# A change to a kernel

A Trainium2 kernel in raw Bass. Each change is traced through the code before it is run; then its result is given, and at the end why.

## The inputs

The reference program's inputs, by name, type and shape:

~~~text
x: float32 [6250, 64]
src: int32 [200000]
dst: int32 [200000]
edge_attr_16: float32 [200000, 16]
edge_weight: float32 [200000]
edge_weight_n2: float32 [200000]
L0_gnn_W1n: float32 [64, 128]
L0_gnn_b1n: float32 [128]
L0_gnn_W1r: float32 [64, 128]
L0_gnn_Wl1: float32 [64, 128]
L0_gnn_bl1: float32 [128]
L0_gnn_W2n: float32 [128, 64]
L0_gnn_b2n: float32 [64]
L0_gnn_W2r: float32 [128, 64]
L0_gnn_Wl2: float32 [128, 64]
L0_gnn_bl2: float32 [64]
L2_gnn_W: float32 [64, 64]
L2_gnn_b: float32 [64]
L2_gnn_deg_coeff: float32 [2]
L2_gnn_coeff_param: float32 [3]
L2_gnn_scale_param: float32 [1]
L3_gnn_W: float32 [64, 64]
L3_gnn_w_att: float32 [1, 144]
L3_gnn_bias: float32 [64]
~~~

## The kernel

This version passes the check below. Parts that the changes do not touch are left out, as marked.

~~~python
from contextlib import ExitStack
import numpy as np
import concourse.bass as bass
from concourse import mybir
F32 = mybir.dt.float32
I32 = mybir.dt.int32
I16 = mybir.dt.int16
BF16 = mybir.dt.bfloat16
ALU = mybir.AluOpType
ACT = mybir.ActivationFunctionType
AX = mybir.AxisListType.X
P = 128
N = 6250
E = 200000
D = 64
NB = 49
NP = P * NB
LASTN = N - (NB - 1) * P
C = 1563
LASTE = E - (P - 1) * C
EP = P * C
ZROW = EP
K = 48
W = 66
NT = 4
TR = NP + P
# ... lines 27 to 32 stand in the diff
FORCE = 0.5
class Queue:
    def __init__(self, sem):
        self.sem, self.count, self.items = sem, 0, []
    def op(self, make, *tokens):
        self.count += 1
        self.items.append((make, tokens, self.sem, 1))
        return self.sem, self.count
    def raw(self, make, *tokens):
        self.items.append((make, tokens, None, 0))
    def dma(self, make, slot, *tokens):
        slot[1] += 16
        self.items.append((make, tokens, slot[0], 16))
        return slot[0], slot[1]
# ... lines 47 to 56 left out
class Section:
    def __init__(self, name, sem):
        self.name, self.new, self.slots = name, sem, []
        self.sp, self.act, self.pool, self.pe, self.dve = (Queue(sem(f"{name}_{n}")) for n in ("sp", "act", "pool", "pe", "dve"))
        self.all = (self.sp, self.act, self.pool, self.pe, self.dve)
    def slot(self, name):
        self.slots.append([self.new(f"{self.name}_{name}"), 0])
        return self.slots[-1]
# ... lines 65 to 74 left out
def gnn_kernel(nc, x, src, dst, eattr, ew, ew2, W1n, b1n, W1r, Wl1, bl1, W2n, b2n, W2r, Wl2, bl2,
               W2g, b2g, dcoef, cpar, spar, W3, watt, bias3, out):
    with ExitStack() as ctx:
# ... lines 78 to 81 left out
        def dram(name, shape, dt=F32):
            return nc.dram_tensor(name, shape, dt, kind="Internal").ap()
# ... lines 84 to 86 left out
        AXD = dram("AXD", (EP + NP, 1))
        T2 = dram("T2", (NP, D))
        T3 = dram("T3", (NP, D))
        T4 = dram("T4", (NP, W))
        T5 = dram("T5", (NP, W))
        SRT = dram("SRT", (C, P), I16)
# ... lines 93 to 100 stand in the diff
            if start is not None:
                uoff[0] = start
            uoff[0] += n
            assert uoff[0] <= 22000
            return U[:, uoff[0] - n:uoff[0]]
        srci = sb("srci", [P, C], I32)
        dsti = sb("dsti", [P, C], I32)
        dstf = sb("dstf", [P, C])
        cont = sb("cont", [P, C])
        base = sb("base", [P, C])
        ea = sb("ea", [P, C])
        E3 = sb("E3", [P, NC, BF])
        X = sb("X", [P, NB, D])
        A = sb("A", [P, NB, W])
        T = sb("T", [P, NB, W])
        ident = sb("ident", [P, P])
# ... lines 117 to 119 left out
        iotaf = sb("iotaf", [P, P])
        iotab = sb("iotab", [P, P], BF16)
        iotap = sb("iotap", [P, 1])
        WmT = sb("WmT", [P, P])
        Wp = sb("Wp", [P, P])
        Wst = sb("Wst", [P, P])
        W2c = sb("W2c", [P, P])
        wtmp = sb("wtmp", [P, P])
        bias1 = sb("bias1", [P, 2])
        bias1s = sb("bias1s", [P, 1])
        brow = sb("brow", [P, 3, D])
# ... lines 131 to 133 left out
        sc = sb("sc", [P, 48])
        deg = sb("deg", [P, NB])
        rdeg = sb("rdeg", [P, NB])
        dis = sb("dis", [P, NB])
        nod = sb("nod", [P, 8, NB])
# ... lines 139 to 142 left out
        flag = sb("flag", [1, 4], I32)
        carry = sb("carry", [P, 2, W])
        inc = sb("inc", [P, W])
        edge = sb("edge", [P, 8, NB])
        idx2 = sb("idx2", [P, 2, K], I32)
        catT = sb("catT", [P, 2, P])
        hT = sb("hT", [P, 2, P])
        small = sb("small", [P, P])
        small2 = sb("small2", [P, P])
        trf = sb("trf", [P, 1])
        spare = sb("spare", [P, NB])
        onesf = sb("onesf", [P, P])
        ps = [ctx.enter_context(nc.psum_tensor(f"ps{i}", [P, 512], F32)) for i in range(8)]
# ... lines 156 to 162 stand in the diff
            return [v for v in t if v]
        def node_rows(dr):
            return dr.rearrange("(b p) f -> p b f", p=P)
        def scan_block(dve, ring, b, i, width, d0, init, tok, d0tok=()):
            k0, n = BLOCKS[b]
# ... lines 168 to 172 left out
        def layernorm(S, *tok):
            act, dve = S.act, S.dve
            l1 = dve.op(lambda e: e.tensor_reduce(nod[:, 0, :], X[:, :, :], AX, ALU.add), *tok)
            l2 = dve.op(lambda e: e.tensor_scalar(nod[:, 0, :], nod[:, 0, :], 1.0 / D, None, ALU.mult), l1)
            l3 = dve.op(lambda e: e.tensor_tensor(X[:, :, :], X[:, :, :], bc(nod[:, 0, :].unsqueeze(2), g3), ALU.subtract), l2)
            l4 = dve.op(lambda e: e.tensor_tensor(T[:, :, 0:D], X[:, :, :], X[:, :, :], ALU.mult), l3)
            l5 = dve.op(lambda e: e.tensor_reduce(nod[:, 1, :], T[:, :, 0:D], AX, ALU.add), l4)
            l6 = dve.op(lambda e: e.tensor_scalar(nod[:, 1, :], nod[:, 1, :], 1.0 / D, 1e-5, ALU.mult, ALU.add), l5)
# ... lines 181 to 186 stand in the diff
            for b in range(NB):
                i = b % 2
                c3 = pe.op(lambda e, b=b, i=i: e.transpose(ps[i][0:D, 0:P], X[:, b, :], ident[:, :]), f0[i])
                f0[i] = c4 = act.op(lambda e, i=i: e.activation(catT[0:D, i, :], ps[i][0:D, 0:P], ACT.Copy), c3, f1[i])
                f1[i] = c5 = pe.op(lambda e, i=i: e.matmul(ps[2 + i][:, 0:D], catT[0:D, i, :], wt[:, :], start=True, stop=True), c4, f2[i])
                f2[i] = evac(b, ps[2 + i][:, 0:D], c5)
            return f2[(NB - 1) % 2]
        def sage(S, Rres, done, busy):
            act, pe, dve = S.act, S.pe, S.dve
            cat = [small, small2]
            f = {(n, i): [done, *busy] for n in ("cat", "p0", "catT", "p2", "hT", "p6") for i in range(2)}
            for b in range(NB):
                i = b % 2
                c1 = dve.op(lambda e, b=b, i=i: e.tensor_copy(cat[i][:, 0:D], A[:, b, 0:D]), *f["cat", i])
                c2 = dve.op(lambda e, b=b, i=i: e.tensor_copy(cat[i][:, D:P], X[:, b, :]))
                c3 = pe.op(lambda e, i=i: e.transpose(ps[i][:, 0:P], cat[i][:, :], ident[:, :]), c2, *f["p0", i])
                f["cat", i] = [c3]
                c4 = dve.op(lambda e, i=i: e.tensor_copy(catT[:, i, :], ps[i][:, 0:P]), c3, *f["catT", i])
                f["p0", i] = [c4]
                c5 = pe.op(lambda e, i=i: e.matmul(ps[2 + i][:, 0:P], Wst[:, :], catT[:, i, :], start=True, stop=True), c4, *f["p2", i])
                f["catT", i] = [c5]
                c6 = act.op(lambda e, i=i: e.activation(hT[:, i, :], ps[2 + i][:, 0:P], ACT.Relu, bias=bias1s[:, :]), c5, *f["hT", i])
                f["p2", i] = [c6]
                c7 = pe.op(lambda e, i=i: e.matmul(ps[6 + i][:, 0:P], hT[:, i, :], W2c[:, :], start=True, stop=True), c6, *f["p6", i])
                f["hT", i] = [c7]
                dve.op(lambda e, b=b, i=i: e.tensor_copy(T[:, b, 0:D], ps[6 + i][:, 0:D]), c7)
                c9 = dve.op(lambda e, b=b, i=i: e.tensor_tensor(Rres[:, b, :], ps[6 + i][:, D:P], brow[:, 0, :], ALU.add), c7)
                f["p6", i] = [c9]
            return c9
        def head(S):
# ... lines 217 to 228 left out
            load_edges(sp, dsti[:, :], dst, t_dpad)
            Wt1, Wt2 = Aflat[:, 0:C], Tflat[:, 0:C]
            load_edges(sp, Wt1, ew, t_z1)
            t_ld = load_edges(sp, Wt2, ew2, t_z2)
            sp.dma(lambda e: e.dma_start(X[:, 0:NB - 1, :], node_rows(x[0:(NB - 1) * P, :])), s_ldx)
# ... lines 234 to 239 stand in the diff
            lw(Wst[0:D, :], W1n)
            lw(Wst[D:P, :], W1r)
            lw(wtmp[D:P, :], Wl1)
            lw(W2c[:, 0:D], W2n)
            lw(W2c[:, D:P], W2r)
# ... lines 245 to 263 left out
            pool.op(lambda e: e.iota(spare[:, :], pattern=[[P, NB]], base=EP, channel_multiplier=1, **imp))
            pool.op(lambda e: e.iota(trf[:, :], pattern=[[0, 1]], base=NP, channel_multiplier=1, **imp))
            for m, cmp, fill, cm, st, o in ((ident, ALU.not_equal, 1.0, 1, -1, o0), (trilo, ALU.is_gt, 0.0, 1, -1, o1),
                                            (triup, ALU.is_gt, 0.0, -1, 1, o2), (triin, ALU.is_ge, 0.0, -1, 1, o4)):
                t_cst = pool.op(lambda e, m=m, cmp=cmp, fill=fill, cm=cm, st=st: e.affine_select(
# ... lines 269 to 274 stand in the diff
            t_slot0 = act.dma(lambda e: e.dma_start(slotv, E3[:, :, :].rearrange("p c f -> p (c f)")), S.slot("slot0"), e1, e2)
            zt = region(1600, 20400)
            t_zt = dve.op(lambda e: e.memset(zt, 0.0))
            act.dma(lambda e: e.dma_start(S66[ZROW:ZROW + 1, :], zt[0:1, 0:W]), s_zero, t_zt)
            t_zero = act.dma(lambda e: e.dma_start(AXD[0:EP, :].rearrange("(p k) f -> p (k f)", p=P), zt[:, 0:C]), s_zero, t_zt)
# ... lines 280 to 287 left out
            b4 = act.op(lambda e: e.activation(sc[:, 13:14], sc[:, 13:14], ACT.Ln, bias=1.0), b3)
            b5 = dve.op(lambda e: e.scalar_tensor_tensor(sc[:, 14:15], sc[:, 5:6], 0.0, sc[:, 13:14], ALU.max, ALU.add), b4)
            b6 = dve.op(lambda e: e.tensor_tensor(sc[:, 15:16], sc[:, 14:15], sc[:, 12:13], ALU.mult), b5, a4)
            t_sc = dve.op(lambda e: e.tensor_scalar(sc[:, 16:19], sc[:, 8:11], sc[:, 15:16], None, ALU.mult), b6)
            c1 = dve.op(lambda e: e.tensor_scalar(Wt2, Wt2, sc[:, 0:1], sc[:, 1:2], ALU.mult, ALU.add), t_ld, t_lw)
# ... lines 293 to 301 stand in the diff
            t2 = dve.op(lambda e: e.tensor_scalar(it[2], srci[:, :], 127, None, ALU.bitwise_and))
# ... lines 303 to 310 stand in the diff
            t6 = dve.op(lambda e: e.tensor_scalar(rank, dhi, dhi[:, C - 1:C], None, ALU.is_equal))
            lc = nod[:, 0, :]
            prev = [t6, t6]
            for j in range(NB):
                u = (junk0, junk1)[j % 2]
# ... lines 316 to 322 left out
            t_off = dve.op(lambda e: e.tensor_copy(off, ps[6][:, 0:NB]), m2)
            oh, cum, cp = (oh0, oh1), (cum0, cum1), [None, None]
            for j in range(NB):
                i = j % 2
                to = pool.op(lambda e, i=i, j=j: e.tensor_scalar(oh[i], shi, float(j), None, ALU.is_equal), d1, *some(cp[i]))
# ... lines 328 to 355 stand in the diff
            d1 = dve.op(lambda e: e.tensor_scalar(WmT[:, :], ps[7][:, 0:P], dstf[:, C - 1:C], None, ALU.is_equal), m1)
# ... lines 357 to 363 stand in the diff
            dve.op(lambda e: e.tensor_copy(iDst0[:, :], dsti[:, 0:1]))
            HB = 8
            ohl = junk0[:, 0:1024].bitcast(BF16).rearrange("p (a k j) -> p a k j", a=2, k=HB)
            ohh = junk1[:, 0:400].bitcast(BF16).rearrange("p (a k j) -> p a k j", a=2, k=HB)
            used = [t_pos, t_pos]
            for g in range((C + HB - 1) // HB):
                q, c0 = g % 2, g * HB
# ... lines 371 to 377 stand in the diff
                for k in range(m):
                    tp = pe.op(lambda e, q=q, k=k, c=c0 + k: e.matmul(
                        ps[4][:, 0:NB], ohl[:, q, k, :], ohh[:, q, k, 0:NB], start=(c == 0), stop=(c == C - 1)), td)
                used[q] = tp
            h1 = dve.op(lambda e: e.tensor_copy(deg[:, :], ps[4][:, 0:NB]), tp)
# ... lines 383 to 389 left out
            i3 = dve.op(lambda e: e.tensor_scalar(nod[:, 5, :], deg[:, :], 0.5, None, ALU.is_ge), h1)
            i4 = dve.op(lambda e: e.tensor_scalar(nod[:, 6, :], nod[:, 3, :], float(-1 - ZROW), None, ALU.add), h6)
            i5 = dve.op(lambda e: e.tensor_tensor(nod[:, 6, :], nod[:, 6, :], nod[:, 5, :], ALU.mult), i4, i3)
            dve.op(lambda e: e.tensor_scalar(iEnd[:, :], nod[:, 6, :], float(ZROW), None, ALU.add), i5)
            j1 = dve.op(lambda e: e.tensor_tensor(nod[:, 7, :], nod[:, 4, :], spare[:, :], ALU.subtract), i2)
# ... lines 395 to 401 stand in the diff
            eab = [r.rearrange("p (k f) -> p k f", f=16) for r in (oh0[:, 0:768], oh1[:, 0:768])]
            s_ea = [S.slot("ea0"), S.slot("ea1")]
            z_ea = [dve.op(lambda e, i=i: e.memset(eab[i], 0.0), t_pos) for i in range(2)]
            for b, (k0, n) in enumerate(BLOCKS):
                i = b % 2
                te = act.dma(lambda e, i=i, k0=k0, n=n: e.dma_start(
# ... lines 408 to 410 left out
                if nl:
                    te = act.dma(lambda e, i=i, k0=k0, nl=nl: e.dma_start(
                        eab[i][P - 1:P, 0:nl, :],
                        eattr[(P - 1) * C + k0:(P - 1) * C + k0 + nl, :].rearrange("(p k) f -> p k f", p=1)),
                        s_ea[i], z_ea[i])
# ... lines 416 to 423 stand in the diff
            Z = region(6144)
            s_g = [S.slot(f"g{i}") for i in range(5)]
            s_st = [S.slot(f"st{i}") for i in range(5)]
            s_n, s_zero, s_tr, s_tb = S.slot("n"), S.slot("zero"), S.slot("tr"), S.slot("tb")
            zt = ring[:, 4, :, :].rearrange("p k f -> p (k f)")
# ... lines 429 to 461 left out
            def sum_pass(table, tabtok):
# ... lines 463 to 478 left out
                ta = pool.dma(lambda e: e.indirect_dma_start(
                    out=S64, out_offset=ADDR(ap=iFirst[:, 0:1], axis=0), in_=inc[:, 0:D], in_offset=None,
                    compute_op=ALU.add), s_n, tc, t_zero, *done)
                for bb in range(NB):
                    t = pool.dma(lambda e, bb=bb: e.indirect_dma_start(
# ... lines 484 to 493 stand in the diff
            n1 = dve.op(lambda e: e.tensor_tensor(A[:, :, 0:D], A[:, :, 0:D], bc(rdeg[:, :].unsqueeze(2), g3), ALU.mult), t_agg)
            n2 = dve.op(lambda e: e.tensor_tensor(A[:, :, 0:D], A[:, :, 0:D], Rres, ALU.add), n1)
            n3 = dve.op(lambda e: e.tensor_tensor(X[:, :, :], X[:, :, :], A[:, :, 0:D], ALU.add), n2, t_t2)
            n4 = layernorm(S, n3)
# ... lines 498 to 500 left out
            n1 = dve.op(lambda e: e.tensor_tensor(A[:, :, 0:D], A[:, :, 0:D], bc(dis[:, :].unsqueeze(2), g3), ALU.mult), t_agg)
            n3 = dve.op(lambda e: e.tensor_tensor(X[:, :, :], X[:, :, :], A[:, :, 0:D], ALU.add), n1, t_t3)
            n4 = layernorm(S, n3)
            z66 = dve.op(lambda e: e.memset(T[:, :, D:W], 0.0), n4)
            t_p = project(S, Wg, n4, lambda b, pa, t: dve.op(
# ... lines 506 to 624 left out
            for t in range(NT):
                tl = sp.dma(lambda e, t=t: e.dma_start(A[:, :, 0:D], node_rows(ACC[t][0:NP, :])), s_al, last_sc[t], dn)
                dn = dve.op(lambda e: e.tensor_tensor(X[:, :, :], X[:, :, :], A[:, :, 0:D], ALU.add), tl, q4)
            layernorm(S, dn, t_g)
        def fast(S):
            sp, act, pool, pe, dve = S.all
            s_tb = S.slot("tb")
# ... lines 632 to 715 stand in the diff
                            Xs[:, j, :, :].rearrange("p s f -> p (s f)"), start=(j == 0), stop=(j == NB - 1)),
                            tl, t_xs, *some(acc[i % 2]))
# ... lines 718 to 728 stand in the diff
            n1 = dve.op(lambda e: e.tensor_tensor(A[:, :, 0:D], A[:, :, 0:D], bc(dis[:, :].unsqueeze(2), g3), ALU.mult), t)
            n3 = dve.op(lambda e: e.tensor_tensor(X[:, :, :], X[:, :, :], A[:, :, 0:D], ALU.add), n1)
            n4 = layernorm(S, n3)
            t_p = project(S, Wg, n4, lambda b, pa, t: dve.op(
                lambda e: e.tensor_tensor(T[:, b, 0:D], pa, brow[:, 1, :], ALU.add), t))
            q1 = dve.op(lambda e: e.tensor_tensor(A[:, :, 0:D], T[:, :, 0:D], T[:, :, 0:D], ALU.mult), t_p)
            q2 = dve.op(lambda e: e.tensor_reduce(nod[:, 1, :], A[:, :, 0:D], AX, ALU.add), q1)
            q3 = act.op(lambda e: e.activation(T[:, :, D], nod[:, 1, :], ACT.Sqrt), q2)
            q4 = dve.op(lambda e: e.scalar_tensor_tensor(X[:, :, :], T[:, :, 0:D], sc[:, 18:19], X[:, :, :], ALU.mult, ALU.add), q2)
            G = 7
# ... lines 739 to 752 stand in the diff
            abank = [None] * 2
            scal = {}
# ... lines 755 to 776 stand in the diff
                cbank[h] = act.op(lambda e: e.activation(
                    W_, ps[h][:, 0:65 * G].rearrange("p (k f) -> p k f", f=65), ACT.Copy), tc, *some(wfree[j % 2]))
                got[n] = (cbank[h], tr)
            def products(n):
                h, j, i0 = n % 2, n // NQ, G * (n % NQ)
# ... lines 782 to 788 left out
            def coefficient(j, *tok):
                a, b_, c_, d_ = (edge[:, x_ + j % 2, :] for x_ in (0, 2, 4, 6))
                v1 = dve.op(lambda e: e.tensor_scalar(a, a, 1e-8, None, ALU.max), *tok)
                v2 = dve.op(lambda e: e.reciprocal(c_, a), v1)
                v3 = dve.op(lambda e: e.tensor_tensor(b_, b_, c_, ALU.mult), v2)
# ... lines 794 to 807 stand in the diff
                for k in range(G):
                    s_, i = G * (m % 3) + k, G * (m % NQ) + k
                    cfree[s_] = tp = pe.op(lambda e, s_=s_, i=i: e.matmul(
                        ps[4 + j % 2][:, 0:D], co[:, s_, :], Wc[:, j % 2, i, 0:D], start=(i == 0), stop=(i == NB - 1)),
# ... lines 812 to 818 left out
            hot, got, wt, done = {}, {}, {}, {}
# ... lines 820 to 839 left out
        def tail(S):
# ... lines 841 to 870 left out
            t_ai = dve.op(lambda e: e.tensor_tensor(ea[:, :], ea[:, :], ail[:, :], ALU.add), t_ai)
            free, done = [()] * 5, [None] * 5
            prev = None
            for b, (k0, n) in enumerate(BLOCKS):
                i = b % 5
                tg = gather_block(b, i, T5, W, *free[i], *([t_t5] if b == 0 else []))
                R = ring[:, i, 0:n, :]
# ... lines 878 to 925 left out
            for bb in range(NB):
                t = pool.dma(lambda e, bb=bb: e.indirect_dma_start(
                    out=A[:, bb, :], out_offset=None, in_=S66,
                    in_offset=ADDR(ap=iEnd[:, bb:bb + 1], axis=0)), s_n, ta, q4)
            n1 = dve.op(lambda e: e.tensor_scalar(nod[:, 1, :], A[:, :, D], 1e-16, None, ALU.add), t)
            n2 = dve.op(lambda e: e.reciprocal(nod[:, 2, :], nod[:, 1, :]), n1)
            n3 = dve.op(lambda e: e.tensor_tensor(A[:, :, 0:D], A[:, :, 0:D], bc(nod[:, 2, :].unsqueeze(2), g3), ALU.mult), n2)
            n4 = dve.op(lambda e: e.tensor_tensor(A[:, :, 0:D], A[:, :, 0:D], bc(brow[:, 2, :].unsqueeze(1), g3), ALU.add), n3)
            n5 = dve.op(lambda e: e.tensor_tensor(X[:, :, :], X[:, :, :], A[:, :, 0:D], ALU.add), n4)
            n6 = layernorm(S, n5, t_t5)
# ... lines 936 to 942 stand in the diff
        met = [sem("met_head"), sem("met_layers"), sem("met_end")]
        block = ctx.enter_context(nc.Block())
        def program(eng, n):
            H.run(eng, H.all[n], met[0])
# ... lines 947 to 974 left out
def kernel(**inputs):
# ... lines 976 to 979 left out
    for name in _INS:
        a = np.ascontiguousarray(inputs[name])
        arrays[f"in_{name}_dram"] = a
        args.append(nc.dram_tensor(f"in_{name}_dram", a.shape, mybir.dt.from_np(a.dtype), kind="ExternalInput").ap())
    args.append(nc.dram_tensor("out_0_dram", (N, D), F32, kind="ExternalOutput").ap())
# ... lines 985 to 987 left out
~~~

## The check

Each version is built for the chip and then run in the instruction-level simulator with its race detector on. The run must end, and the outputs must be finite and agree with the reference within bounds. A version can fail by a data race, a semaphore race, a deadlock, NaN or inf, wrong values, a read of memory that it has not written, or a refusal by the build. The simulator fills memory that was never written with NaN and refuses most reads of bytes that still belong to an earlier tile. The race detector takes semaphore waits and drains, with what follows from them, as order. Queue order serves between TensorE's matmuls and transposes, except in the row-tile case below; on another engine it does not order a compute instruction's write after an earlier compute instruction's read, whatever the distance. It also counts as data races, when nothing orders them, two engines on one PSUM bank and 32-partition quadrant, reads included; two matmuls from different row tiles of one tiling mode into one bank and quadrant; and two Pool instructions in which different Q7 cores both read or both write the same 16 partitions, the cores being counted from each operand's start partition. A wait on an engine's compute instruction covers its earlier compute instructions. Most reads of SBUF or PSUM bytes last written under another tensor's name are refused, padding included.

## Change 1, to the kernel above

~~~diff
--- before.py
+++ after.py
@@ -27,6 +27,9 @@
 NC = NB * NB
 SLOTS = P * NC
 BF = 3
+EB = 4096
+LATE = 5632
+LIM = [min(C, EB // P * (i + 1) + (LATE - EB) // P) for i in range(NB)]
 BIG = 1e30
 BLOCKS = [(k, min(K, C - k)) for k in range(0, C, K)]
 ADDR = bass.IndirectOffsetOnAxis
@@ -93,8 +96,8 @@
         ACC = [dram(f"ACC{i}", (TR, D)) for i in range(NT)]
         SLOT = dram("SLOT", (SLOTS, BF))
         AD = dram("AD", (NB, P, NB * P), BF16)
-        SROW = dram("SROW", (NC, P), BF16)
-        DROW = dram("DROW", (NC, P), BF16)
+        ROWS = dram("ROWS", (NC, 2, P), BF16)
+        REC = dram("REC", (4, EP))
         U = sb("U", [P, 22000])
         uoff = [0]
         def region(n, start=None):
@@ -156,7 +159,7 @@
         g3 = [P, NB, D]
         Aflat = A[:, :, :].rearrange("p a b -> p (a b)")
         Tflat = T[:, :, :].rearrange("p a b -> p (a b)")
-        iPos = Tflat[:, C:2 * C].bitcast(I32)
+        E3v = E3[:, :, :].rearrange("p (i j) f -> p i j f", j=NB)
         def bc(ap, shape):
             return ap.to_broadcast(shape)
         def some(*t):
@@ -181,6 +184,13 @@
             l7 = act.op(lambda e: e.activation(nod[:, 2, :], nod[:, 1, :], ACT.Sqrt), l6)
             l8 = dve.op(lambda e: e.reciprocal(nod[:, 3, :], nod[:, 2, :]), l7)
             return dve.op(lambda e: e.tensor_tensor(X[:, :, :], X[:, :, :], bc(nod[:, 3, :].unsqueeze(2), g3), ALU.mult), l8)
+        def split(S, srct, to, n, tmp, *tok):
+            act, dve = S.act, S.dve
+            a = act.op(lambda e: e.activation(to[:, :, 0, 0:n], srct, ACT.Copy), *tok)
+            b = dve.op(lambda e: e.tensor_tensor(tmp, srct, to[:, :, 0, 0:n], ALU.subtract), a, *tok)
+            c = act.op(lambda e: e.activation(to[:, :, 1, 0:n], tmp, ACT.Copy), b)
+            d_ = dve.op(lambda e: e.tensor_tensor(tmp, tmp, to[:, :, 1, 0:n], ALU.subtract), c)
+            return dve.op(lambda e: e.tensor_copy(to[:, :, 2, 0:n], tmp), d_)
         def project(S, wt, done, evac):
             act, pe = S.act, S.pe
             f0, f1, f2 = [done, done], [done, done], [done, done]
@@ -234,6 +244,8 @@
             t_ldx = sp.dma(lambda e: e.dma_start(X[0:LASTN, NB - 1, :], x[(NB - 1) * P:N, :]), s_ldx, t_x0)
             def lw(dstap, srcap):
                 return act.dma(lambda e: e.dma_start(dstap, srcap), s_lw)
+            t_ei = pool.op(lambda e: e.iota(cont[:, :], pattern=[[1, C]], base=0, channel_multiplier=C,
+                                            allow_small_or_imprecise_dtypes=True))
             lw(sc[:, 0:2], dcoef.partition_broadcast(P))
             lw(sc[:, 2:5], cpar.partition_broadcast(P))
             lw(sc[:, 5:6], spar.partition_broadcast(P))
@@ -269,6 +281,7 @@
                     out=m[:, :], in_=m[:, :], compare_op=cmp, fill=fill, base=0, pattern=[[st, P]],
                     channel_multiplier=cm), o)
             s_zero = S.slot("zero")
+            s_e3 = [S.slot(f"e3{i}") for i in range(4)]
             e1 = dve.op(lambda e: e.memset(E3[:, :, 0:2], -1.0))
             e2 = dve.op(lambda e: e.memset(E3[:, :, 2:3], 0.0))
             slotv = SLOT.rearrange("(p c) f -> p (c f)", p=P)
@@ -293,9 +306,8 @@
             c2 = act.op(lambda e: e.activation(base[:, :], Wt2, ACT.Abs), c1)
             c3 = act.op(lambda e: e.activation(base[:, :], base[:, :], ACT.Exp, scale=-1.0), c2)
             c4 = act.op(lambda e: e.activation(base[:, :], base[:, :], ACT.Ln, bias=1.0), c3)
-            rec = region(C * BF, 0).rearrange("p (k f) -> p k f", f=BF)
-            shi, dhi, cblk, junk0, junk1, oh0, oh1, cum0, cum1 = (region(C) for _ in range(9))
-            rank = region(C)
+            slo, shi, cblk, cum1, dlo, dhi, junk0, junk1, oh0, oh1, cum0, rank = (region(C, 0 if n == 0 else None) for n in range(12))
+            stg = [region(512).rearrange("p (f j) -> p f j", f=4) for _ in range(3)]
             it = [r.bitcast(I32) for r in (junk0, junk1, cum0, cum1)]
             t0 = dve.op(lambda e: e.tensor_scalar(it[0], srci[:, :], 7, None, ALU.logical_shift_right), t_ld, s_pad)
             t1 = dve.op(lambda e: e.tensor_scalar(it[1], dsti[:, :], 7, None, ALU.logical_shift_right), t_ld)
@@ -303,8 +315,8 @@
             t3 = dve.op(lambda e: e.tensor_scalar(it[3], dsti[:, :], 127, None, ALU.bitwise_and))
             dve.op(lambda e: e.tensor_copy(shi, it[0]), t3)
             t5 = dve.op(lambda e: e.tensor_copy(dhi, it[1]))
-            act.op(lambda e: e.activation(rec[:, :, 0], it[2], ACT.Copy), t3)
-            t_r0 = act.op(lambda e: e.activation(rec[:, :, 1], it[3], ACT.Copy), t3)
+            act.op(lambda e: e.activation(slo, it[2], ACT.Copy), t3)
+            t_r0 = act.op(lambda e: e.activation(dlo, it[3], ACT.Copy), t3)
             t_df = act.op(lambda e: e.activation(dstf[:, :], dsti[:, :], ACT.Copy), t_ld)
             dve.op(lambda e: e.memset(cblk[:, 0:1], 1.0))
             dve.op(lambda e: e.tensor_tensor(cblk[:, 1:C], dhi[:, 1:C], dhi[:, 0:C - 1], ALU.is_equal), t5)
@@ -328,28 +340,58 @@
                 ts = dve.op(lambda e, i=i, j=j: e.tensor_tensor_scan(cum[i], cblk, oh[i], off[:, j:j + 1], ALU.mult, ALU.add),
                             to, t_off, t_r0, *some(cp[i]))
                 cp[i] = dve.op(lambda e, i=i: e.copy_predicated(rank, oh[i].bitcast(I32), cum[i]), ts, *some(cp[1 - i]))
-            e1 = dve.op(lambda e: e.tensor_scalar(cum0, rank, float(P), -1.0, ALU.min, ALU.add), *cp)
-            e2 = dve.op(lambda e: e.scalar_tensor_tensor(cum1, shi, float(NB), dhi, ALU.mult, ALU.add), *cp)
-            t_pos = dve.op(lambda e: e.scalar_tensor_tensor(iPos[:, :], cum0, float(NC), cum1, ALU.mult, ALU.add), e1, e2)
-            f1 = dve.op(lambda e: e.tensor_reduce(sc[:, 36:37], rank, AX, ALU.max))
+            s_rc = S.slot("rc")
+            for f, plane in ((0, slo), (1, dlo)):
+                sp.dma(lambda e, f=f, plane=plane: e.dma_start(REC[f].rearrange("(p k) -> p k", k=C), plane), s_rc, t_r0)
             c5 = dve.op(lambda e: e.scalar_tensor_tensor(base[:, :], Wt2, 0.0, base[:, :], ALU.max, ALU.add), c4)
             c6 = dve.op(lambda e: e.tensor_tensor(base[:, :], base[:, :], Wt1, ALU.mult), c5)
             c7 = dve.op(lambda e: e.tensor_tensor(Wt2, srci[:, :], dsti[:, :], ALU.not_equal), c6)
             c8 = dve.op(lambda e: e.tensor_tensor(base[:, :], base[:, :], Wt2, ALU.mult), c7)
-            t_rec = dve.op(lambda e: e.tensor_copy(rec[:, :, 2], base[:, :]), c8)
-            s_slot = S.slot("slot")
-            for k in range(C):
-                t_slot = pool.dma(lambda e, k=k: e.indirect_dma_start(
-                    out=SLOT, out_offset=ADDR(ap=iPos[:, k:k + 1], axis=0), in_=rec[:, k, :], in_offset=None),
-                    s_slot, t_pos, t_rec, t_r0, t_slot0)
+            sp.dma(lambda e: e.dma_start(REC[2].rearrange("(p k) -> p k", k=C), base[:, :]), s_rc, c8)
+            e1 = dve.op(lambda e: e.tensor_scalar(cum0, rank, float(P), -1.0, ALU.min, ALU.add), *cp)
+            e2 = dve.op(lambda e: e.scalar_tensor_tensor(cum1, dhi, float(NB), shi, ALU.mult, ALU.add), *cp)
+            f1 = dve.op(lambda e: e.tensor_reduce(sc[:, 36:37], rank, AX, ALU.max), *cp)
+            t_pos = dve.op(lambda e: e.scalar_tensor_tensor(rank, cum0, float(NC), cum1, ALU.mult, ALU.add), e1, e2, f1)
+            t_rc = sp.dma(lambda e: e.dma_start(REC[3].rearrange("(p k) -> p k", k=C), rank), s_rc, t_pos)
+            g1 = dve.op(lambda e: e.scalar_tensor_tensor(junk0, dhi, float(-EB), cont[:, :], ALU.mult, ALU.add), t_ei, *prev)
+            g2 = dve.op(lambda e: e.tensor_reduce(sc[:, 38:39], junk0, AX, ALU.max), g1)
+            f1 = dve.op(lambda e: e.scalar_tensor_tensor(sc[:, 36:37], sc[:, 38:39], float(P + 1 - LATE), sc[:, 36:37], ALU.add, ALU.max), g2, f1)
+            recA = U[:, 0:BF * C].rearrange("p (c f) -> p c f", f=BF)
+            iPos = U[:, BF * C:4 * C].bitcast(I32)
+            recv = REC.rearrange("f (c q) -> c f q", q=P)
+            s_sg = [S.slot(f"sg{i}") for i in range(3)]
+            gfree, bfree, placed = [None] * 3, [()] * 4, []
+            for t, c0 in enumerate(range(0, C, P)):
+                m, i, b = min(P, C - c0), t % 3, t % 4
+                tl = sp.dma(lambda e, c0=c0, m=m, i=i: e.dma_start(stg[i][0:m, :, :], recv[c0:c0 + m, :, :]),
+                            s_sg[i], t_rc, *some(gfree[i]))
+                for f in range(4):
+                    gfree[i] = tp = pe.op(lambda e, m=m, i=i, b=b, f=f: e.transpose(
+                        ps[b][:, P * f:P * f + m], stg[i][0:m, f, :], ident[0:m, 0:m]), tl, *bfree[b])
+                ta = act.op(lambda e, m=m, c0=c0, b=b: e.activation(
+                    recA[:, c0:c0 + m, :].rearrange("p c f -> p f c"),
+                    ps[b][:, 0:BF * P].rearrange("p (f j) -> p f j", j=P)[:, :, 0:m], ACT.Copy), tp, t_rc)
+                td = dve.op(lambda e, m=m, c0=c0, b=b: e.tensor_copy(iPos[:, c0:c0 + m], ps[b][:, BF * P:BF * P + m]), ta, t_rc)
+                bfree[b] = (ta, td)
+                placed.append((ta, td))
+            s_slot = [S.slot(f"place{i}") for i in range(4)]
+            ready = [None] * NB
+            for i in range(NB):
+                for k in range(LIM[i - 1] if i else 0, LIM[i]):
+                    ready[i] = pool.dma(lambda e, k=k: e.indirect_dma_start(
+                        out=SLOT, out_offset=ADDR(ap=iPos[:, k:k + 1], axis=0), in_=recA[:, k, :], in_offset=None),
+                        s_slot[i % 4], t_slot0, *placed[k // P], *(some(ready[i - 4]) if i >= 4 else ()))
+            for i in range(NB):
+                ready[i] = sp.dma(lambda e, i=i: e.dma_start(E3v[:, i, :, :], slotv[:, i * NB * BF:(i + 1) * NB * BF].rearrange("p (j f) -> p j f", f=BF)),
+                                  s_e3[i % 4], *[ready[r] for r in range(max(0, i - 3), i + 1)])
             f2 = pe.op(lambda e: e.transpose(ps[7][0:1, 0:P], sc[:, 36:37], ident[:, :]), f1, d1)
             f3 = dve.op(lambda e: e.tensor_reduce(sc[0:1, 37:38], ps[7][0:1, 0:P], AX, ALU.max), f2)
-            t_flag = dve.op(lambda e: e.tensor_scalar(flag[0:1, 0:1], sc[0:1, 37:38], float(P) + FORCE, None, ALU.is_gt), f3)
+            dve.op(lambda e: e.tensor_scalar(flag[0:1, 0:1], sc[0:1, 37:38], float(P) + FORCE, None, ALU.is_gt), f3)
             dve.op(lambda e: e.tensor_tensor(Wst[D:P, :], Wst[D:P, :], wtmp[D:P, :], ALU.add), t_lw)
             dve.op(lambda e: e.tensor_tensor(W2c[:, D:P], W2c[:, D:P], small[:, 0:D], ALU.add), t_lw)
             dve.op(lambda e: e.tensor_tensor(brow[:, 0, :], brow[:, 0, :], small2[:, 0:D], ALU.add), t_lw)
             dve.op(lambda e: e.tensor_tensor(bias1s[:, :], bias1[:, 0:1], bias1[:, 1:2], ALU.add), t_lw)
-            dve.op(lambda e: e.memset(cont[:, 0:1], 0.0))
+            dve.op(lambda e: e.memset(cont[:, 0:1], 0.0), f1)
             dve.op(lambda e: e.tensor_tensor(cont[:, 1:C], dstf[:, 1:C], dstf[:, 0:C - 1], ALU.is_equal), t_df)
             m1 = pe.op(lambda e: e.matmul(ps[7][:, 0:P], bc(dstf[:, 0:1], [P, P]), ident[:, :], start=True, stop=True), t_df, f3)
             m2 = pe.op(lambda e: e.matmul(ps[6][:, 0:P], bc(dstf[:, C - 1:C], [P, P]), ident[:, :], start=True, stop=True), t_off)
@@ -357,7 +399,7 @@
             dve.op(lambda e: e.tensor_tensor(WmT[:, :], WmT[:, :], triup[:, :], ALU.mult), d1)
             d2 = dve.op(lambda e: e.tensor_scalar(Wp[:, :], ps[6][:, 0:P], dstf[:, 0:1], None, ALU.is_equal), m2)
             dve.op(lambda e: e.tensor_tensor(Wp[:, :], Wp[:, :], trilo[:, :], ALU.mult), d2)
-            g1 = dve.op(lambda e: e.tensor_scalar(cum0, dstf[:, :], dstf[:, 0:1], None, ALU.is_equal), t_pos)
+            g1 = dve.op(lambda e: e.tensor_scalar(cum0, dstf[:, :], dstf[:, 0:1], None, ALU.is_equal), t_pos, t_df)
             g2 = dve.op(lambda e: e.tensor_reduce(sc[:, 20:21], cum0, AX, ALU.add), g1)
             g3_ = dve.op(lambda e: e.tensor_scalar(sc[:, 21:22], iotap[:, :], float(C), -1.0, ALU.mult, ALU.add))
             dve.op(lambda e: e.tensor_tensor(iFirst[:, :], sc[:, 20:21], sc[:, 21:22], ALU.add), g2, g3_)
@@ -371,7 +413,7 @@
                 m = min(HB, C - c0)
                 dve.op(lambda e, q=q, c0=c0, m=m: e.tensor_tensor(
                     ohl[:, q, 0:m, :], bc(iotaf[:, :].unsqueeze(1), [P, m, P]),
-                    bc(rec[:, c0:c0 + m, 1].unsqueeze(2), [P, m, P]), ALU.is_equal), used[q], t_r0)
+                    bc(dlo[:, c0:c0 + m].unsqueeze(2), [P, m, P]), ALU.is_equal), used[q], t_r0)
                 td = dve.op(lambda e, q=q, c0=c0, m=m: e.tensor_tensor(
                     ohh[:, q, 0:m, 0:NB], bc(iotaf[:, 0:NB].unsqueeze(1), [P, m, NB]),
                     bc(dhi[:, c0:c0 + m].unsqueeze(2), [P, m, NB]), ALU.is_equal))
@@ -395,7 +437,7 @@
             j2 = dve.op(lambda e: e.tensor_tensor(nod[:, 7, :], nod[:, 7, :], nod[:, 5, :], ALU.mult), j1, i3)
             dve.op(lambda e: e.tensor_tensor(iStart[:, :], nod[:, 7, :], spare[:, :], ALU.add), j2)
             k1 = dve.op(lambda e: e.tensor_scalar(nod[:, 1, :], deg[:, :], 1.0, None, ALU.max), h1)
-            dve.op(lambda e: e.reciprocal(rdeg[:, :], nod[:, 1, :]), k1)
+            t_rdeg = dve.op(lambda e: e.reciprocal(rdeg[:, :], nod[:, 1, :]), k1)
             k3 = act.op(lambda e: e.activation(nod[:, 0, :], nod[:, 1, :], ACT.Sqrt), k1)
             k4 = dve.op(lambda e: e.reciprocal(dis[:, :], nod[:, 0, :]), k3)
             dve.op(lambda e: e.tensor_tensor(dis[:, :], dis[:, :], nod[:, 5, :], ALU.mult), k4)
@@ -416,8 +458,97 @@
                 y1 = dve.op(lambda e, i=i, n=n: e.tensor_tensor(eab[i][:, 0:n, :], eab[i][:, 0:n, :],
                                                                 bc(war[:, 64:80].unsqueeze(1), [P, n, 16]), ALU.mult), te, t_lw)
                 z_ea[i] = dve.op(lambda e, i=i, k0=k0, n=n: e.tensor_reduce(ea[:, k0:k0 + n], eab[i][:, 0:n, :], AX, ALU.add), y1)
-            sp.dma(lambda e: e.dma_start(E3[:, :, :].rearrange("p c f -> p (c f)"), slotv), S.slot("e3"), t_slot)
-            return t_flag
+            pairs(S, ready, [t_rdeg, te, t_zero, *z_ea, *used], recA)
+        def pairs(S, ready, before, recA):
+            sp, act, pool, pe, dve = S.all
+            NA, ONB = 3, 8
+            arow = [region(NB * 64, 4 * C if i == 0 else None).bitcast(BF16) for i in range(NA)]
+            Xs = region(NB * 96).bitcast(BF16).rearrange("p (b s f) -> p b s f", s=3, f=D)
+            OS = region(ONB * 64).bitcast(BF16).rearrange("p (k j) -> p k j", j=P)
+            OD = region(ONB * 64).bitcast(BF16).rearrange("p (k j) -> p k j", j=P)
+            rst = [region(P).bitcast(BF16) for _ in range(2)]
+            s_st = [S.slot(f"st{i}") for i in range(NA)]
+            s_rw = [S.slot("rw0"), S.slot("rw1")]
+            cat = [small, small2]
+            rowv = ROWS.rearrange("(j i) f r -> i j (f r)", i=NB)
+            t_xs = split(S, X[:, :, :], Xs, D, A[:, :, 0:D], *before)
+            groups = [(g, min(4, NB - g)) for g in range(0, NB, 4)]
+            ohd, bank = [()] * (ONB // 4), [()] * 3
+            stored, used, acc = [()] * NA, [()] * NA, [()] * 2
+            f = {n: [()] * 2 for n in ("cat", "catT", "hT", "rst")}
+            f.update(turned=[()], h=[()], out=[()])
+            def after(i):
+                q = i % 2
+                t = {}
+                def concat():
+                    t[1] = dve.op(lambda e: e.tensor_scalar(cat[q][:, 0:D], A[:, i, 0:D], rdeg[:, i:i + 1], None, ALU.mult),
+                                  *acc[q], *f["cat"][q])
+                    t[2] = act.op(lambda e: e.activation(cat[q][:, D:P], X[:, i, :], ACT.Copy), *f["cat"][q], t_xs)
+                def turn():
+                    t[3] = pe.op(lambda e: e.transpose(ps[3][:, 256:384], cat[q][:, :], ident[:, :]), t[1], t[2], *f["turned"][0])
+                    f["cat"][q] = (t[3],)
+                    t[4] = act.op(lambda e: e.activation(catT[:, q, :], ps[3][:, 256:384], ACT.Copy), t[3], *f["catT"][q])
+                    f["turned"][0] = (t[4],)
+                def hidden():
+                    t[5] = pe.op(lambda e: e.matmul(ps[4][:, 0:P], Wst[:, :], catT[:, q, :], start=True, stop=True), t[4], *f["h"][0])
+                    f["catT"][q] = (t[5],)
+                    t[6] = act.op(lambda e: e.activation(hT[:, q, :], ps[4][:, 0:P], ACT.Relu, bias=bias1s[:, :]), t[5], *f["hT"][q])
+                    f["h"][0] = (t[6],)
+                def finish():
+                    t[7] = pe.op(lambda e: e.matmul(ps[5][:, 0:P], hT[:, q, :], W2c[:, :], start=True, stop=True), t[6], *f["out"][0])
+                    f["hT"][q] = (t[7],)
+                    a = act.op(lambda e: e.activation(T[:, i, 0:D], ps[5][:, 0:D], ACT.Copy), t[7])
+                    t[8] = dve.op(lambda e: e.tensor_tensor(X[:, i, :], X[:, i, :], ps[5][:, D:P], ALU.add), a)
+                    f["out"][0] = (a, t[8])
+                def bias():
+                    dve.op(lambda e: e.tensor_tensor(X[:, i, :], X[:, i, :], brow[:, 0, :], ALU.add), t[8])
+                def rows():
+                    for x_ in range(2):
+                        a = pe.op(lambda e, x_=x_: e.transpose(ps[3][0:NB, P * x_:P * x_ + P], E3v[:, i, :, x_], ident[:, :]),
+                                  ready[i], *f["turned"][0])
+                    b = act.op(lambda e: e.activation(rst[q][0:NB, :], ps[3][0:NB, 0:2 * P], ACT.Copy), a, *f["rst"][q])
+                    f["turned"][0] = (b,)
+                    f["rst"][q] = (act.dma(lambda e: e.dma_start(rowv[i], rst[q][0:NB, :]), s_rw[q], b),)
+                return {2: concat, 4: turn, 6: hidden, 8: finish, 9: bias, 10: rows}
+            def use(i, g, m, tc):
+                q = i % 2
+                for k in range(m):
+                    j = g + k
+                    t = pe.op(lambda e, j=j: e.matmul(
+                        ps[6 + q][:, 0:192], arow[i % NA][:, P * j:P * j + P],
+                        Xs[:, j, :, :].rearrange("p s f -> p (s f)"), start=(j == 0), stop=(j == NB - 1)),
+                        tc, t_xs, *acc[q])
+                if g + m == NB:
+                    acc[q] = (dve.op(lambda e: e.tensor_reduce(
+                        A[:, i, 0:D], ps[6 + q][:, 0:192].rearrange("p (s f) -> p f s", f=D), AX, ALU.add), t),)
+                    stored[i % NA] = (act.dma(lambda e: e.dma_start(AD[i], arow[i % NA]), s_st[i % NA], tc),)
+                    used[i % NA] = (t,)
+            pend, steps, gg = None, {}, 0
+            for i in range(NB):
+                for n, (g, m) in enumerate(groups):
+                    o, pb_ = gg % (ONB // 4) * 4, gg % 3
+                    gg += 1
+                    for k in range(m):
+                        c = i * NB + g + k
+                        dve.op(lambda e, c=c, s=o + k: e.tensor_scalar(OS[:, s, :], iotab[:, :], E3[:, c, 0:1], None, ALU.is_equal),
+                               ready[i], *ohd[o // 4])
+                        td = dve.op(lambda e, c=c, s=o + k: e.tensor_scalar(OD[:, s, :], iotab[:, :], E3[:, c, 1:2], None, ALU.is_equal))
+                    for k in range(m):
+                        tp = pe.op(lambda e, k=k, s=o + k, b=pb_: e.matmul(
+                            ps[b][:, P * k:P * k + P], OS[:, s, :], OD[:, s, :], start=True, stop=True), td, *bank[pb_])
+                    ohd[o // 4] = (tp,)
+                    tc = act.op(lambda e, i=i, g=g, m=m, b=pb_: e.activation(
+                        arow[i % NA][:, P * g:P * (g + m)], ps[b][:, 0:P * m], ACT.Copy), tp, *stored[i % NA], *used[i % NA])
+                    bank[pb_] = (tc,)
+                    if pend:
+                        use(*pend)
+                    pend = (i, g, m, tc)
+                    if n in steps:
+                        steps[n]()
+                steps = after(i)
+            use(*pend)
+            for n in sorted(steps):
+                steps[n]()
         def slow(S):
             sp, act, pool, pe, dve = S.all
             ring = region(5 * K * W, 0).rearrange("p (s k f) -> p s k f", s=5, f=W)
@@ -484,10 +615,14 @@
                         out=A[:, bb, 0:D], out_offset=None, in_=S64,
                         in_offset=ADDR(ap=iEnd[:, bb:bb + 1], axis=0)), s_n, ta)
                 return t
+            s_x = S.slot("x")
+            z1 = dve.op(lambda e: e.memset(X[:, NB - 1, :], 0.0))
+            sp.dma(lambda e: e.dma_start(X[:, 0:NB - 1, :], node_rows(x[0:(NB - 1) * P, :])), s_x)
+            t_x = sp.dma(lambda e: e.dma_start(X[0:LASTN, NB - 1, :], x[(NB - 1) * P:N, :]), s_x, z1)
             t_agg = sum_pass(x, (t_srt,))
             Rres = Z[:, 0:NB * D].rearrange("p (b f) -> p b f", f=D)
             n1 = dve.op(lambda e: e.tensor_tensor(A[:, :, 0:D], A[:, :, 0:D], bc(rdeg[:, :].unsqueeze(2), g3), ALU.mult), t_agg)
-            c9 = sage(S, Rres, n1, ps7)
+            c9 = sage(S, Rres, n1, [*ps7, t_x])
             ps7[:] = [c9]
             t_t2 = sp.dma(lambda e: e.dma_start(node_rows(T2), T[:, :, 0:D]), s_tb, c9)
             t_agg = sum_pass(T2, (t_t2,))
@@ -632,84 +767,18 @@
             NA = 4
             arow = [region(NB * 64, 0 if i == 0 else None).bitcast(BF16) for i in range(NA)]
             Xs = region(NB * 96).bitcast(BF16).rearrange("p (b s f) -> p b s f", s=3, f=D)
-            ONB = 8
-            OS = region(ONB * 64).bitcast(BF16).rearrange("p (k j) -> p k j", j=P)
-            OD = region(ONB * 64).bitcast(BF16).rearrange("p (k j) -> p k j", j=P)
-            Rres = region(NB * D).rearrange("p (b f) -> p b f", f=D)
-            s_st = [S.slot(f"st{i}") for i in range(NA)]
             s_ar = [S.slot(f"ar{i}") for i in range(NA)]
-            def split(srct, to, n, tmp, *tok):
-                a = act.op(lambda e: e.activation(to[:, :, 0, 0:n], srct, ACT.Copy), *tok)
-                b = dve.op(lambda e: e.tensor_tensor(tmp, srct, to[:, :, 0, 0:n], ALU.subtract), a, *tok)
-                c = act.op(lambda e: e.activation(to[:, :, 1, 0:n], tmp, ACT.Copy), b)
-                d_ = dve.op(lambda e: e.tensor_tensor(tmp, tmp, to[:, :, 1, 0:n], ALU.subtract), c)
-                return dve.op(lambda e: e.tensor_copy(to[:, :, 2, 0:n], tmp), d_)
             acc = [None, None]
             def evac(i, tp):
                 q = i % 2
                 acc[q] = dve.op(lambda e, i=i, q=q: e.tensor_reduce(
                     A[:, i, 0:D], ps[6 + q][:, 0:192].rearrange("p (s f) -> p f s", f=D), AX, ALU.add), tp)
                 return acc[q]
-            t_xs = split(X[:, :, :], Xs, D, A[:, :, 0:D])
-            groups = [(g, min(4, NB - g)) for g in range(0, NB, 4)]
-            ohd = [None] * (ONB // 4)
-            bank = [None] * 4
-            stored = [None] * NA
-            pend = None
-            gg = 0
-            def use(p):
-                i, g, m, tc = p
-                for k in range(m):
-                    j = g + k
-                    t = pe.op(lambda e, i=i, j=j: e.matmul(
-                        ps[6 + i % 2][:, 0:192], arow[i % NA][:, P * j:P * j + P],
-                        Xs[:, j, :, :].rearrange("p s f -> p (s f)"), start=(j == 0), stop=(j == NB - 1)),
-                        tc, t_xs, *some(acc[i % 2]))
-                if g + m == NB:
-                    evac(i, t)
-                    stored[i % NA] = sp.dma(lambda e, i=i: e.dma_start(AD[i], arow[i % NA]), s_st[i % NA], tc)
-                    used[i % NA] = t
-            used = [None] * NA
-            for i in range(NB):
-                for g, m in groups:
-                    o, pb_ = gg % (ONB // 4) * 4, gg % 4
-                    gg += 1
-                    for k in range(m):
-                        c = (g + k) * NB + i
-                        dve.op(lambda e, c=c, s=o + k: e.tensor_scalar(OS[:, s, :], iotab[:, :], E3[:, c, 0:1], None, ALU.is_equal),
-                               *some(ohd[o // 4]))
-                        td = dve.op(lambda e, c=c, s=o + k: e.tensor_scalar(OD[:, s, :], iotab[:, :], E3[:, c, 1:2], None, ALU.is_equal))
-                    for k in range(m):
-                        tp = pe.op(lambda e, k=k, s=o + k, b=pb_: e.matmul(
-                            ps[b][:, P * k:P * k + P], OS[:, s, :], OD[:, s, :], start=True, stop=True), td, *some(bank[pb_]))
-                    ohd[o // 4] = tp
-                    tc = bank[pb_] = act.op(lambda e, i=i, g=g, m=m, b=pb_: e.activation(
-                        arow[i % NA][:, P * g:P * (g + m)], ps[b][:, 0:P * m], ACT.Copy), tp, *some(stored[i % NA], used[i % NA]))
-                    if pend:
-                        use(pend)
-                    pend = (i, g, m, tc)
-            use(pend)
-            rst = [catT[:, i, :].bitcast(BF16)[:, 0:P] for i in range(2)]
-            s_rw = [S.slot("rw0"), S.slot("rw1")]
-            rw, rp = [None, None], [None, None]
-            n = 0
-            for f, dr in ((0, SROW), (1, DROW)):
-                for c0 in range(0, NC, P):
-                    m = min(P, NC - c0)
-                    q = n % 2
-                    n += 1
-                    t = pe.op(lambda e, c0=c0, m=m, f=f, q=q: e.transpose(ps[q][0:m, 0:P], E3[:, c0:c0 + m, f], ident[:, :]),
-                              bank[q], *some(rp[q]))
-                    rp[q] = act.op(lambda e, m=m, q=q: e.activation(rst[q][0:m, :], ps[q][0:m, 0:P], ACT.Copy), t, *some(rw[q]))
-                    rw[q] = sp.dma(lambda e, c0=c0, m=m, q=q, dr=dr: e.dma_start(dr[c0:c0 + m, :], rst[q][0:m, :]), s_rw[q], rp[q])
-            t_rows = rw
-            n1 = dve.op(lambda e: e.tensor_tensor(A[:, :, 0:D], A[:, :, 0:D], bc(rdeg[:, :].unsqueeze(2), g3), ALU.mult), *acc)
-            c9 = sage(S, Rres, n1, [*rp, *bank, *rw])
-            def count_pass(table, ready):
-                t_xs = split(table, Xs, D, A[:, :, 0:D], ready)
+            def count_pass(table, *ready):
+                t_xs = split(S, table, Xs, D, A[:, :, 0:D], *ready)
                 for i in range(NB):
                     r = i % NA
-                    tl = sp.dma(lambda e, i=i, r=r: e.dma_start(arow[r], AD[i]), s_ar[r], *some(used[r]), *[s for s in stored])
+                    tl = sp.dma(lambda e, i=i, r=r: e.dma_start(arow[r], AD[i]), s_ar[r], *some(used[r]))
                     for j in range(NB):
                         t = pe.op(lambda e, i=i, j=j, r=r: e.matmul(
                             ps[6 + i % 2][:, 0:192], arow[r][:, P * j:P * j + P],
@@ -718,11 +787,10 @@
                     used[r] = t
                     last = evac(i, t)
                 return last
-            acc[0] = acc[1] = c9
-            t = count_pass(T[:, :, 0:D], c9)
+            used = [None] * NA
+            t = count_pass(T[:, :, 0:D])
             n1 = dve.op(lambda e: e.tensor_tensor(A[:, :, 0:D], A[:, :, 0:D], bc(rdeg[:, :].unsqueeze(2), g3), ALU.mult), t)
-            n2 = dve.op(lambda e: e.tensor_tensor(A[:, :, 0:D], A[:, :, 0:D], Rres, ALU.add), n1)
-            n3 = dve.op(lambda e: e.tensor_tensor(X[:, :, :], X[:, :, :], A[:, :, 0:D], ALU.add), n2)
+            n3 = dve.op(lambda e: e.tensor_tensor(X[:, :, :], X[:, :, :], A[:, :, 0:D], ALU.add), n1)
             n4 = layernorm(S, n3)
             n5 = dve.op(lambda e: e.tensor_tensor(T[:, :, 0:D], X[:, :, :], bc(dis[:, :].unsqueeze(2), g3), ALU.mult), n4)
             t = count_pass(T[:, :, 0:D], n5)
@@ -739,14 +807,13 @@
             NR = 6
             NQ = NB // G
             Ws = region(NB * 99, 0).bitcast(BF16).rearrange("p (b s f) -> p b s f", s=3, f=W)
-            rS = [region(G * 64).bitcast(BF16) for _ in range(NR)]
-            rD = [region(G * 64).bitcast(BF16) for _ in range(NR)]
+            rw = [region(2 * G * 64).bitcast(BF16) for _ in range(NR)]
             Wc = region(2 * NB * 65).rearrange("p (a b f) -> p a b f", a=2, f=65)
             pr = [region(G * D).rearrange("p (k f) -> p k f", f=D) for _ in range(2)]
             NCO = 3 * G
             POOLK = (1, 3, 5)
             co = region(NCO * P).rearrange("p (k j) -> p k j", j=P)
-            t_ws = split(T[:, :, 0:65], Ws, 65, A[:, :, 0:65], q3, t_p, q4)
+            t_ws = split(S, T[:, :, 0:65], Ws, 65, A[:, :, 0:65], q3, t_p, q4)
             s_rs = [S.slot(f"rs{i}") for i in range(NR)]
             rfree, cbank, rbank, wfree, prf = [()] * NR, [None] * 2, [None] * 2, [None] * 2, [None] * 2
             cfree = [None] * NCO
@@ -755,22 +822,20 @@
             st = dict(n=0, c=0)
             def columns(n):
                 r, c0 = n % NR, G * n
-                sp.dma(lambda e: e.dma_start(rS[r], SROW[c0:c0 + G, :].rearrange("c r -> (c r)").partition_broadcast(P)),
-                       s_rs[r], *rfree[r], *t_rows, t_ws)
-                tl = sp.dma(lambda e: e.dma_start(rD[r], DROW[c0:c0 + G, :].rearrange("c r -> (c r)").partition_broadcast(P)), s_rs[r])
-                dve.op(lambda e: e.tensor_scalar(rS[r], rS[r], iotap[:, 0:1], None, ALU.is_equal), tl)
-                hot[n] = dve.op(lambda e: e.tensor_scalar(rD[r], rD[r], iotap[:, 0:1], None, ALU.is_equal))
+                tl = sp.dma(lambda e: e.dma_start(rw[r], ROWS[c0:c0 + G, :, :].rearrange("c f r -> (c f r)").partition_broadcast(P)),
+                            s_rs[r], *rfree[r], t_ws)
+                hot[n] = dve.op(lambda e: e.tensor_scalar(rw[r], rw[r], iotap[:, 0:1], None, ALU.is_equal), tl)
             def ends(n):
                 r, h, j, i0 = n % NR, n % 2, n // NQ, G * (n % NQ)
                 for k in range(G):
                     for s_ in range(3):
                         tc = pe.op(lambda e, k=k, s_=s_: e.matmul(
-                            ps[h][:, 65 * k:65 * k + 65], rD[r][:, P * k:P * k + P], Ws[:, i0 + k, s_, 0:65],
+                            ps[h][:, 65 * k:65 * k + 65], rw[r][:, 2 * P * k + P:2 * P * k + 2 * P], Ws[:, i0 + k, s_, 0:65],
                             start=(s_ == 0), stop=(s_ == 2)), hot[n], t_ws, *some(cbank[h]))
                 for k in range(G):
                     for s_ in range(3):
                         tr = pe.op(lambda e, k=k, s_=s_: e.matmul(
-                            ps[2 + h][:, 65 * k:65 * k + 65], rS[r][:, P * k:P * k + P], Ws[:, j, s_, 0:65],
+                            ps[2 + h][:, 65 * k:65 * k + 65], rw[r][:, 2 * P * k:2 * P * k + P], Ws[:, j, s_, 0:65],
                             start=(s_ == 0), stop=(s_ == 2)), *some(rbank[h]))
                 rfree[r] = (tr,)
                 W_ = Wc[:, j % 2, i0:i0 + G, :]
@@ -794,14 +859,14 @@
                 v4 = dve.op(lambda e: e.tensor_scalar(a, b_, 0.0, sc[:, 16:17], ALU.max, ALU.mult), v3)
                 v5 = dve.op(lambda e: e.tensor_scalar(c_, b_, 0.0, sc[:, 17:18], ALU.min, ALU.mult), v3)
                 v6 = dve.op(lambda e: e.tensor_tensor(a, a, c_, ALU.add), v4, v5)
-                scal[j] = dve.op(lambda e: e.tensor_tensor(d_, a, E3[:, j * NB:j * NB + NB, 2], ALU.mult), v6)
+                scal[j] = dve.op(lambda e: e.tensor_tensor(d_, a, E3v[:, :, j, 2], ALU.mult), v6)
             def weights(m):
                 j = m // NQ
                 for k in range(G):
-                    s_, c, i = G * (m % 3) + k, G * m + k, G * (m % NQ) + k
+                    s_, i = G * (m % 3) + k, G * (m % NQ) + k
                     q = pool if k in POOLK else dve
-                    wt[s_] = q.op(lambda e, s_=s_, c=c, i=i: e.tensor_scalar(
-                        co[:, s_, :], iotaf[:, :], E3[:, c, 0:1], edge[:, 6 + j % 2, i:i + 1], ALU.is_equal, ALU.mult),
+                    wt[s_] = q.op(lambda e, s_=s_, i=i: e.tensor_scalar(
+                        co[:, s_, :], iotaf[:, :], E3v[:, i, j, 0:1], edge[:, 6 + j % 2, i:i + 1], ALU.is_equal, ALU.mult),
                         scal[j], *some(cfree[s_]))
             def spread(m):
                 j = m // NQ
@@ -936,7 +1001,7 @@
             sp.dma(lambda e: e.dma_start(node_rows(out[0:(NB - 1) * P, :]), X[:, 0:NB - 1, :]), s_out, n6)
             sp.dma(lambda e: e.dma_start(out[(NB - 1) * P:N, :], X[0:LASTN, NB - 1, :]), s_out, n6)
         H, SL, FA, TA = (Section(n, sem) for n in ("h", "s", "f", "t"))
-        t_flag = head(H)
+        head(H)
         slow(SL)
         fast(FA)
         tail(TA)
~~~

### Trace

1. Hunks in order.
 - Constants EB, LATE, LIM.
 - DRAM: ROWS replaces SROW/DROW; REC is added.
 - iPos leaves T; the view E3v is added.
 - `split` moves out of `fast`.
 - Pool iota into cont (t_ei); slots s_e3.
 - U is laid out again: slo..rank (12 regions of C), stg (3×512).
 - Records go through REC, stg, PE transposes in ps[0..3], then recA/iPos; 49 placing groups on s_slot[0..3]; 49 E3 loads on s_e3.
 - cont memset gains `f1`; `cum0` gains t_df; ohl reads dlo; t_rdeg is named.
 - New `pairs` inside head: arow, Xs, OS, OD, rst, banks 0-7, AD, ROWS, X, T, A.
 - `slow` reloads X.
 - `fast` loses the counting and sage; `rw` merges rS/rD.
 - E3v replaces E3 indices at the end; t_flag is dropped.

2. Space in U. The 12 regions end at 18756 and stg at 20292; zt stays at 20400..22000. recA is U[0:4689] (slo, shi, cblk) and iPos U[4689:6252] (cum1). pairs starts at 4*C = 6252: arow to 15660, Xs to 20364, OS to 20876, OD to 21388, rst to 21644. All fit under 22000. In `fast`, 4851+5376+6370+896+2688 = 20181 also fits.

3. Is recA written over live slo/shi/cblk? `ta` waits `tp, t_rc`. t_rc is the full count 64 of s_rc, so the REC[0] read of slo has landed. t_rc follows t_pos, which follows e2 (last reader of shi) and the scans (cblk). iPos over cum1: `td` waits `ta, t_rc`, and t_pos read cum1. Closed by the `t_rc` waits.

4. Record trips. t=0: c0=0, m=128, stage 0, bank 0. t=4: stage 1 waits gfree[1], bank 0 waits (ta,td) of t=0. t=12: c0=1536, m=27, `ps[b][:, P*f:P*f+m]`, each a [27,128] input with ident[0:27,0:27]. ACT reads the bank first; DVE waits ta, so two readers never share it at once. The s_sg slot is reused only after PE has consumed its earlier load.

5. Could junk0's reuse by ohl overtake g2's read on DVE? ohl waits only t_pos and t_r0, both older than g2. Between them stands `memset(cont[:, 0:1], 0.0), f1`, where f1 waited g2; DVE cannot reach ohl before that wait. That line also protects cont from g1's read.

6. Placing. LIM[0]=44, LIM[1]=76, LIM[47]=1548, LIM[48]=1563. Group i+4 waits ready[i] on the shared s_slot, so counts are unambiguous. A block-i edge placed at or after LIM[i] has e - 4096*dhi ≥ 5632; then 5632+129-5632 = 129 > 128.5 and the flag selects slow. Otherwise later scatters write positions dhi*NB+shi of other blocks than load i reads. Load i waits placing i and the already replaced loads i-3..i-1, so earlier placings are covered by the chain; load i+4 follows load i through load i+3. E3's WAR with slot0 is covered by t_slot0.

7. PSUM in pairs. Counting cycles ps[0..2] under `bank`; ps[3] under `turned`, shared by turn and rows; ps[4] under `h`; ps[5] under `out` holding both readers, the second waiting the first; ps[6+q] under `acc`. Head's readers of those banks precede DVE work that PE waits through td. Closed.

8. Rows and steps. There are 13 groups, n=0..12, so steps 2..10 all run, and row 48's run at the end. At row 1 n=0, use() sets acc[0], stored[0], used[0]; concat at n=2 reads A[:,0]. Row 3 reuses arow[0] with stored[0] and used[0]. rowv index j*NB+i agrees with `columns`, c0=G*n, and with `E3v[:, i, j, 0:1]`. X gets R and the bias, so `fast` dropping Rres agrees.

9. `before` = `[t_rdeg, te, t_zero, *z_ea, *used]`. zt under OS: t_zero is the later DMA on s_zero, covering the S66 row too. stg, ohl and ohh: `used` is a later PE instruction. eab: z_ea. The regions are covered.

10. Who writes X before `split(S, X[:, :, :], Xs, ...)`? `sp.dma(... X[:, 0:NB - 1, :] ..., s_ldx)` and `t_ldx = sp.dma(... X[0:LASTN, NB - 1, :] ..., s_ldx, t_x0)`. The first read is `a = act.op(activation(to[:, :, 0, 0:n], srct, Copy), *tok)` with tok = before. Does any member imply s_ldx? t_rdeg comes from deg and the edge indices; te and z_ea from eattr; t_zero from zt; used from dlo/dhi. None carries s_ldx. `t_ld` belongs to the edge loads.

11. Could later SP DMAs cover it? SP's REC, stg and E3 DMAs follow the X loads on that queue, and ready[0] is awaited. The Trainium skill's DMA page says completion is not FIFO per issuing engine. Before the change X was first read in `fast`, another section; now the read is inside head. No printed line waits t_ldx. Whether an omitted head line does cannot be seen.

12. Remaining places. The DVE subtract in split reads X under the same tokens, and `X[:, i, :] + ps[5]` writes X later, equally unordered with the load. In `slow`, the reload waits z1 and sage takes t_x. In `fast`, `rw` waits rfree and t_ws. No wait cycle appears: placing needs record evacuation, loads need placing, pairs needs loads.

13. Weighing: layout, placing, banks and row timing close. What stays open is X's load from HBM against split's ACT read: t_ldx is missing from `before`. The load is issued long before, so values would probably be right, but the detector takes semaphore waits and drains, with what follows from them, as order. The forecast is a data race on X; the remaining doubt is an omitted wait on t_ldx in head.

Verdict before the run: it fails with a data race (chance of passing: 36 in 100).

### Result

The version passed the check.

## Why change 1 passed

A near version failed with a data race:

~~~text
PsumBankConflict: PSUM bank conflict (core 0): DVE READ(ps0) and the earlier Activation READ(ps0) both use PSUM bank 0, partitions 0-31, and nothing orders them: the earlier instruction is Activation instruction #31 and engine DVE is only synchronized with Activation instructions through #29.
Prior Instruction I-1843 : ACT Activation wait:S[h_rc]>=64 out=[dt.float32@U_set:[[22000, 128], [1, 3], [3, 128]]] in=[dt.float32@ps0_set:[[512, 128], [1, 384]], 0, 1, 0] func=ActivationFunctionType.Copy  update:S[h_act]++1
[cut]
~~~

From that version to this one (the hunks that bear on the fault; 4 others are left out):

~~~diff
--- before.py
+++ after.py
@@ -372,5 +372,5 @@
                     recA[:, c0:c0 + m, :].rearrange("p c f -> p f c"),
                     ps[b][:, 0:BF * P].rearrange("p (f j) -> p f j", j=P)[:, :, 0:m], ACT.Copy), tp, t_rc)
-                td = dve.op(lambda e, m=m, c0=c0, b=b: e.tensor_copy(iPos[:, c0:c0 + m], ps[b][:, BF * P:BF * P + m]), tp, t_rc)
+                td = dve.op(lambda e, m=m, c0=c0, b=b: e.tensor_copy(iPos[:, c0:c0 + m], ps[b][:, BF * P:BF * P + m]), ta, t_rc)
                 bfree[b] = (ta, td)
                 placed.append((ta, td))
~~~

The change makes two engines evacuate one PSUM bank. Each record tile is transposed into `ps[b]`; ACT copies from the first 384 columns into `recA`, and DVE copies `m` columns from column 384 on into `iPos`. The columns are disjoint, but the check counts two engines on one bank and 32-partition quadrant as a conflict, reads included.

The line that keeps it right is `td`, whose `tensor_copy` waits `ta, t_rc`: DVE starts after ACT's read of that bank. `bfree[b] = (ta, td)` then holds PE's next transpose into the bank until both reads are done.

In the near version `td` waited `tp, t_rc`. `tp` orders each reader after PE but not the readers against each other, so the message names a DVE read and an Activation read of `ps0`. The printed Activation, I-1843, reads 384 columns of `ps0_set`, writes with step 3 into `U_set`, and waits `S[h_rc]>=64`, the four REC stores at 16 each. That fits `ta`, likely at t=0. DVE was synchronized only through Activation #29, while #31 made the read.

The deciding rule is in the check and the message. The Trainium skill's PSUM page agrees: a ScalarE read with a VectorE read on one bank and quadrant raises `PSUM_COLLISION`, even on disjoint columns, so the near version would be at risk on trn2 too.

The trace in hindsight. Steps 11, 12 and 13 went wrong, and step 10 stopped short. Step 10 rightly found no token of `s_ldx` in `[t_rdeg, te, t_zero, *z_ea, *used]`, but it asked only what each token's data comes from, not what its engine had waited on earlier. Step 13 then treated "No printed line waits t_ldx" as a missing wait.

The printed code left a wait on `t_ldx` open. The second X load is kept by name, `t_ldx = sp.dma(...)`, while the first load and the printed `lw` calls discard their tokens. No printed line uses that name, so its consumer, if any, lies among the omitted head lines. A wait there on an engine that `split` follows would order the read. The pass shows the detector found the read ordered.

Step 11 also says X was first read in `fast`; `sage` in `slow` read it on the other path. Step 12 calls the subtract's read and the later write of X "equally unordered with the load"; the pass contradicts that as well.

Step 4 visited the real risk and closed it correctly with "DVE waits ta". The recounted sizes, LIM values and group counts hold.

To carry over. A named token with no printed use leaves a question open where lines are omitted; it does not establish a race.
